# A change to a kernel

A Trainium2 kernel in raw Bass. Each change is traced through the code before it is run; then its result is given, and at the end why.

## The kernel

This version passes the check below. Parts that the changes do not touch are left out, as marked.

~~~python
import math
from contextlib import ExitStack
import numpy as np
import concourse.bass as bass
from concourse import mybir
F32 = mybir.dt.float32
BF16 = mybir.dt.bfloat16
ALU = mybir.AluOpType
ACT = mybir.ActivationFunctionType
AX = mybir.AxisListType
B = 16
L = 4096
D = 64
# ... lines 14 to 16 left out
TILES = 2 * B
NTP = 2 * TP
# ... lines 19 to 24 left out
DH = 16
# ... lines 26 to 39 left out
EARLIER4 = SELECT + TILES
ROUTE_COLUMNS = EARLIER4 + ME * ME
MAXROWS = 3
def after(eng, sem, value):
    if isinstance(value, int) and value <= 0:
        return
    eng.wait_ge(sem, value)
def wait_apart(eng, sem, value, passed):
    if isinstance(value, int):
# ... lines 49 to 52 left out
class Chain:
    def __init__(self, eng, sem, at=0):
        self.eng, self.sem, self.at = eng, sem, at
    def step(self, instruction):
        instruction.then_inc(self.sem, 1)
        self.at = self.at + 1
    def wait(self):
        self.eng.wait_ge(self.sem, self.at)
    def link(self, instruction):
        self.step(instruction)
        self.wait()
def shape_constants():
# ... lines 65 to 87 left out
    at = np.concatenate([steps, np.ones(1, np.float32)]) * np.float32(L - 1)
# ... lines 89 to 95 left out
    one = 0.5 * np.concatenate([np.cos(angle), np.sin(angle[:, 1:BINS - 1])], axis=1)
# ... lines 97 to 103 left out
    route[:, SELECT:SELECT + TILES] = np.kron(np.eye(TILES), np.ones((ME, 1)))
    route[:, EARLIER4:EARLIER4 + ME * ME] = np.tril(np.ones((ME, ME)), -1).ravel()
    return {"c_route": route, "c_ident": np.eye(128, dtype=np.float32), "c_taps": quad, "c_shift": shift, "c_dft": dft, "c_average": average}
def build_tower(nc, x, k64, wout, bout, bg, lq1, lk1, lq2, lk2, ln_gamma, ln_beta,
# ... lines 108 to 111 left out
    NQKVG = 4 * 256
    NW1 = NE * FH
    NM1 = D + ME * MH + ME
    NK64 = NQKVG + NW1 + NM1
    KQ = TILES // 4
    with ExitStack() as ctx:
        def sb(name, shape, dt=F32):
            return ctx.enter_context(nc.sbuf_tensor(name, shape, dt))
        signals = []
        def sem(name):
            signals.append(nc.alloc_semaphore(name=name))
            return signals[-1]
        def end_stages():
            nc.clear_and_free_semaphores(signals)
            signals.clear()
            nc.all_engine_barrier()
        PS = ctx.enter_context(nc.psum_tensor("PS", [128, 8, 512], F32))
        def bank_bf16(k):
            return PS[:, k, :].bitcast(BF16)
        H = sb("H", [128, TILES, D])
        XT = sb("XT", [128, 2, B * NTP], BF16)
        SG = sb("SG", [128, 2, B * NTP])
        ident = sb("ident", [128, 128])
        identb = sb("identb", [128, 128], BF16)
        taps = sb("taps", [128, 4, 128])
        shift = sb("shift", [128, TP])
        dft = sb("dft", [128, 128])
# ... lines 139 to 144 stand in the diff
        LV = sb("LV", [128, 4, DH])
        LS = sb("LS", [128, 8])
        GB = sb("GB", [128, 4])
        st = sb("st", [128, 6, TILES])
        scratch = nc.dram_tensor("parts_scratch", (2, 2, 3, 2, DH, 8, NTP), BF16).ap()
        consts_in = sem("consts_in"); ident_in = sem("ident_in"); windows_in = sem("windows_in"); weights_in = sem("weights_in")
        small_in = sem("small_in")
        windows_zeroed = sem("windows_zeroed"); consts_made = sem("consts_made")
        windows_turned = sem("windows_turned"); windows_copied = sem("windows_copied")
        interpolated = sem("interpolated"); points_ready = sem("points_ready")
        terms_ready = sem("terms_ready"); kernels_ready = sem("kernels_ready")
        spectrum_done = sem("spectrum_done"); squares_ready = sem("squares_ready")
        power_ready = sem("power_ready"); magnitude_ready = sem("magnitude_ready")
        excess_ready = sem("excess_ready"); mask_ready = sem("mask_ready")
        gap_ready = sem("gap_ready"); log_ready = sem("log_ready")
        centered = sem("centered"); csq_ready = sem("csq_ready"); var_ready = sem("var_ready")
        rstd_ready = sem("rstd_ready"); normed = sem("normed"); x1_ready = sem("x1_ready")
        rest_ready = sem("rest_ready"); x2_ready = sem("x2_ready"); x_split = sem("x_split")
        x_turned = sem("x_turned"); xt0_copied = sem("xt0_copied"); xt1_copied = sem("xt1_copied")
        weights_split = sem("weights_split"); gates_done = sem("gates_done"); gates_used = sem("gates_used")
        lam_products = sem("lam_products"); lam_exps = sem("lam_exps"); bout_added = sem("bout_added")
        vec_chain = sem("vec_chain"); act_chain = sem("act_chain"); pool_chain = sem("pool_chain")
        q_done = sem("q_done"); k_done = sem("k_done"); v_done = sem("v_done")
        q_left = sem("q_left"); k_left = sem("k_left")
        q_taken = sem("q_taken"); k_taken = sem("k_taken"); q_second = sem("q_second"); k_second = sem("k_second"); v_copied = sem("v_copied")
        q_parts = sem("q_parts"); k_parts = sem("k_parts")
        q_written = sem("q_written"); k_written = sem("k_written")
        stacks_in = [sem("stacks_in_even"), sem("stacks_in_odd")]
        scores_done = sem("scores_done"); maxes_taken = sem("maxes_taken")
        max_parts = sem("max_parts"); max_turned = sem("max_turned"); max_copied = sem("max_copied")
        max_rows_in = sem("max_rows_in")
        scoresT_done = sem("scoresT_done"); exps_ready = sem("exps_ready")
        quad_done = sem("quad_done"); inv_ready = sem("inv_ready"); quad_scaled = sem("quad_scaled")
        heads_out = sem("heads_out");
# ... lines 179 to 185 stand in the diff
                return one.enter_context(nc.sbuf_tensor(name, shape, dt))
            W = sa("W", [128, TILES, 32])
            SW = sa("SW", [128, KQ, TP])
            TX = sa("TX", [128, 2, KQ, TP])
            TP2 = sa("TP2", [128, 2, KQ, TP])
            TG = sa("TG", [128, 2, KQ, TP])
            SQ = sa("SQ", [128, TILES, D])
            MG = sa("MG", [128, TILES, BINS])
            MZ = sa("MZ", [128, TILES, BINS])
# ... lines 195 to 202 stand in the diff
            @block.sync
            def _(sp):
                sp.wait_ge(windows_zeroed, 1)
                def src(offset, n, width):
                    return bass.AP(tensor=x.tensor, offset=offset, ap=[[HOP, n], [L, B], [1, width]])
                tiles = W[:].rearrange("p (b j) s -> p j b s", j=2)
                for lo, hi in ((0, 112), (112, LAST)):
                    sp.dma_start(tiles[1 + lo:1 + hi, 0, :, 0:TAPS], src(HOP * (1 + lo) - 1, hi - lo, TAPS)).then_inc(windows_in, 16)
                    sp.dma_start(tiles[lo:hi, 1, :, 0:TAPS], src(HOP * (TP + lo) - 1, hi - lo, TAPS)).then_inc(windows_in, 16)
                sp.dma_start(tiles[0:1, 0, :, 1:TAPS], src(0, 1, TAPS - 1)).then_inc(windows_in, 16)
                sp.dma_start(tiles[0:1, 0, :, 0:1], src(0, 1, 1), allow_slow_non_contiguous=True).then_inc(windows_in, 16)
                for half in (0, 64):
                    sp.dma_start(WF[half:half + 64, :], k64).then_inc(weights_in, 16)
                sp.dma_start(WO[:], wout.rearrange("(g p) n -> p g n", g=2)).then_inc(small_in, 16)
                sp.dma_start(BO[:], bass.AP(tensor=bout.tensor, offset=0, ap=[[0, 128], [1, D]])).then_inc(small_in, 16)
                for n, v in enumerate((lq1, lk1, lq2, lk2)):
                    sp.dma_start(LV[:, n, :], bass.AP(tensor=v.tensor, offset=0, ap=[[0, 128], [1, DH]])).then_inc(small_in, 16)
            @block.scalar
            def _(act):
                nc.scalar.preload_act_table_set("natural_log_exp_and_others")
                act.dma_start(ident[:], c_ident).then_inc(ident_in, 16)
                act.dma_start(taps[:], c_taps).then_inc(consts_in, 16)
                act.dma_start(shift[:], c_shift).then_inc(consts_in, 16)
                act.dma_start(dft[:], c_dft).then_inc(consts_in, 16)
                act.dma_start(average[:], c_average).then_inc(consts_in, 16)
                act.dma_start(BG[:], bg.rearrange("(g p) -> p g", g=2), allow_slow_non_contiguous=True).then_inc(small_in, 16)
                for n, v in enumerate((ln_gamma, ln_beta)):
                    act.dma_start(GB[:, n:n + 1], bass.AP(tensor=v.tensor, offset=0, ap=[[0, 4], [1, VH], [1, 1]]), allow_slow_non_contiguous=True).then_inc(small_in, 16)
                chain = Chain(act, act_chain)
                for k in range(2):
# ... lines 233 to 239 stand in the diff
                    part = (slice(None), u, slice(4 * n, 4 * n + 4), slice(None))
                    chain.step(nc.scalar.activation(TG[part], TX[part], ACT.Square, bias=bias[:, 0:1]))
                    chain.step(nc.scalar.activation(TP2[part], TX[part], ACT.Square, bias=bias[:, 1:2]))
                    chain.wait()
                    nc.scalar.activation(TG[part], TG[part], ACT.Exp, scale=-0.5).then_inc(terms_ready, 1)
# ... lines 245 to 250 stand in the diff
                    nc.scalar.activation(MG[:, halves[n], :], SQ[:, halves[n], 0:BINS], ACT.Sqrt).then_inc(magnitude_ready, 1)
                for n in range(2):
                    act.wait_ge(excess_ready, n + 1)
                    nc.scalar.activation(MZ[:, halves[n], :], MZ[:, halves[n], :], ACT.Sigmoid).then_inc(mask_ready, 1)
                nc.scalar.preload_act_table_set("natural_log_exp_and_others")
                for n in range(2):
                    part = (slice(None), halves[n], slice(None))
                    act.wait_ge(gap_ready, n + 1)
                    chain.link(nc.scalar.activation(ML[part], ML[part], ACT.Abs))
                    chain.link(nc.scalar.activation(ML[part], ML[part], ACT.Exp, scale=-1.0))
                    nc.scalar.activation(ML[part], ML[part], ACT.Ln, bias=bias[:, 3:4]).then_inc(log_ready, 1)
                act.wait_ge(lam_products, 2)
                nc.scalar.activation(LS[:, 2:4], LS[:, 0:2], ACT.Exp).then_inc(lam_exps, 1)
                for n in range(2):
                    part = (slice(None), halves[n], slice(None))
                    act.wait_ge(centered, n + 1)
                    nc.scalar.activation(SQ[part], XC[part], ACT.Square).then_inc(csq_ready, 1)
                for n in range(2):
                    act.wait_ge(var_ready, n + 1)
                    chain.link(nc.scalar.activation(st[:, 2, halves[n]], st[:, 1, halves[n]], ACT.Ln, scale=1.0 / D, bias=bias[:, 2:3]))
                    nc.scalar.activation(st[:, 3, halves[n]], st[:, 2, halves[n]], ACT.Exp, scale=-0.5).then_inc(rstd_ready, 1)
                for n in range(2):
                    act.wait_ge(normed, n + 1)
                    nc.scalar.copy(XS[:, halves[n], D:2 * D], XC[:, halves[n], :]).then_inc(x1_ready, 1)
                for n in range(2):
                    act.wait_ge(rest_ready, n + 1)
                    nc.scalar.copy(XS[:, halves[n], 0:D], XC[:, halves[n], :]).then_inc(x2_ready, 1)
                for k in range(4):
                    act.wait_ge(x_turned, k + 1)
                    nc.scalar.copy(XT[:, 0, 1024 * k:1024 * k + 1024], bank_bf16(k)).then_inc(xt0_copied, 1)
            @block.gpsimd
            def _(pool):
                nc.gpsimd.memset(W[:], 0.0).then_inc(windows_zeroed, 1)
                for n, value in enumerate((-0.7, 1.3, EPS, 1.0)):
                    m = nc.gpsimd.memset(bias[:, n:n + 1], value)
                m.then_inc(consts_made, 1)
                pool.wait_ge(ident_in, 16)
# ... lines 288 to 303 stand in the diff
                pe.wait_ge(windows_in, 16 * 6)
                for q in range(KQ):
                    t = nc.tensor.transpose(PS[:, q // 4, 128 * (q % 4):128 * (q % 4) + 128], W[:, 4 * q:4 * q + 4, :], ident[:])
                    if q % 4 == 3:
                        t.then_inc(windows_turned, 1)
                for n in range(2):
                    pe.wait_ge(windows_copied, 2 if n else 1)
                    for u in range(2):
                        value, slope = ((2 + u, 4 + u), (6 + u, u))[n]
                        rhs = SW[:, 4 * n:4 * n + 4, :]
                        nc.tensor.matmul(PS[:, value, :], taps[:, u, :], rhs, start=True, stop=True)
                        nc.tensor.matmul(PS[:, slope, :], taps[:, 2 + u, :], rhs, start=True, stop=True).then_inc(interpolated, 1)
                for q in range(KQ):
                    for u in range(2):
                        pe.wait_ge(kernels_ready, 2 * (q // 4) + u + 1)
                        t = nc.tensor.matmul(PS[:, 2 + q // 2, 128 * (2 * (q % 2) + u):128 * (2 * (q % 2) + u) + 128],
                                             TX[:, u, q, :], dft[:], start=True, stop=True)
                    if q % 2:
                        t.then_inc(spectrum_done, 1)
                pe.wait_ge(consts_made, 2)
                for kind in range(2):
                    for k in range(4):
                        if k % 2 == 0:
                            pe.wait_ge((x2_ready, x_split)[kind], k // 2 + 1)
                        for t in range(8):
                            m = nc.tensor.transpose(bank_bf16(4 * kind + k)[:, 128 * t:128 * t + 128],
# ... lines 330 to 332 left out
            def _(vec):
                chain = Chain(vec, vec_chain)
                vec.wait_ge(weights_in, 32)
                heads = WF[:, 2 * 256:3 * 256].rearrange("p (h v) -> p h v", v=VH)
                chain.link(nc.vector.tensor_reduce(WM8[:], heads, AX.X, ALU.add))
                nc.vector.scalar_tensor_tensor(out=heads, in0=WM8[:].unsqueeze(2).broadcast_to([128, 8, VH]), scalar=-1.0 / VH,
                                               in1=heads, op0=ALU.mult, op1=ALU.add).then_inc(values_centered, 1)
                vec.wait_ge(consts_in, 64)
                sh = shift[:].unsqueeze(1).broadcast_to([128, 4, TP])
                for s, (n, u) in enumerate(((0, 0), (0, 1), (1, 0), (1, 1))):
                    value, slope = ((2 + u, 4 + u), (6 + u, u))[n]
                    part = (slice(None), u, slice(4 * n, 4 * n + 4), slice(None))
                    vec.wait_ge(interpolated, s + 1)
                    chain.link(nc.vector.tensor_tensor(TP2[part], PS[:, slope, :].rearrange("p (q t) -> p q t", q=4), sh, ALU.mult))
                    nc.vector.tensor_tensor(TX[part], PS[:, value, :].rearrange("p (q t) -> p q t", q=4), TP2[part], ALU.add).then_inc(points_ready, 1)
                for s, (n, u) in enumerate(((0, 0), (0, 1), (1, 0), (1, 1))):
                    part = (slice(None), u, slice(4 * n, 4 * n + 4), slice(None))
                    vec.wait_ge(terms_ready, s + 1)
                    nc.vector.tensor_tensor(TX[part], TP2[part], TG[part], ALU.add).then_inc(kernels_ready, 1)
# ... lines 352 to 355 left out
                halves = [slice(0, B), slice(B, TILES)]
# ... lines 357 to 359 left out
                def peak(n):
                    return st[:, 0, halves[n]].unsqueeze(2).broadcast_to([128, B, BINS])
# ... lines 362 to 365 left out
                for n in range(2):
                    part = (slice(None), halves[n], slice(None))
                    vec.wait_ge(mask_ready, n + 1)
                    chain.link(nc.vector.tensor_tensor(MG[part], MG[part], MZ[part], ALU.mult))
                    nc.vector.scalar_tensor_tensor(out=ML[part], in0=peak(n), scalar=-0.9, in1=MG[part], op0=ALU.mult, op1=ALU.add).then_inc(gap_ready, 1)
                    chain.step(nc.vector.scalar_tensor_tensor(out=MZ[part], in0=peak(n), scalar=0.9, in1=MG[part], op0=ALU.mult, op1=ALU.min))
                chain.wait()
                for n in range(2):
                    vec.wait_ge(log_ready, n + 1)
                    chain.step(nc.vector.tensor_tensor(H[:, halves[n], 0:BINS], MZ[:, halves[n], :], ML[:, halves[n], :], ALU.subtract))
                    chain.link(nc.vector.tensor_tensor(H[:, halves[n], BINS:D], MZ[:, halves[n], BINS - 2:0:-1], ML[:, halves[n], BINS - 2:0:-1], ALU.subtract))
                    chain.link(nc.vector.tensor_reduce(st[:, 0, halves[n]], H[:, halves[n], :], AX.X, ALU.add))
                    nc.vector.scalar_tensor_tensor(out=XC[:, halves[n], :], in0=st[:, 0, halves[n]].unsqueeze(2).broadcast_to([128, B, D]), scalar=-1.0 / D,
                                                   in1=H[:, halves[n], :], op0=ALU.mult, op1=ALU.add).then_inc(centered, 1)
# ... lines 380 to 382 left out
                for n in range(2):
                    vec.wait_ge(rstd_ready, n + 1)
                    nc.vector.tensor_tensor(XC[:, halves[n], :], XC[:, halves[n], :], st[:, 3, halves[n]].unsqueeze(2).broadcast_to([128, B, D]), ALU.mult).then_inc(normed, 1)
                for n in range(2):
                    part = (slice(None), halves[n], slice(None))
                    vec.wait_ge(x1_ready, n + 1)
                    nc.vector.tensor_tensor(XC[part], XC[part], XS[:, halves[n], D:2 * D], ALU.subtract).then_inc(rest_ready, 1)
                for n in range(2):
                    part = (slice(None), halves[n], slice(None))
                    vec.wait_ge(x2_ready, n + 1)
                    nc.vector.tensor_tensor(XS[:, halves[n], 2 * D:3 * D], XC[part], XS[:, halves[n], 0:D], ALU.subtract).then_inc(x_split, 1)
                vec.wait_ge(lam_exps, 1)
                chain.link(nc.vector.tensor_tensor(LS[:, 4:5], LS[:, 3:4], LS[:, 2:3], ALU.subtract))
# ... lines 396 to 399 left out
        with ExitStack() as two:
            def sa(name, shape, dt=F32):
                return two.enter_context(nc.sbuf_tensor(name, shape, dt))
# ... lines 403 to 433 left out
            class Signal:
                def __init__(self, i, c):
                    self.n = i * 2 + c if not isinstance(i, int) or i else c
                    self.p = c % 2
                    self.pair = i + c // 2 if not isinstance(i, int) or i or c >= 2 else 0
# ... lines 439 to 442 left out
            def gate_place(n):
                return n % 2, slice(512 * (n // 2), 512 * (n // 2) + 512), PS[:, 2 + n % GATE_BANKS, :]
            def upto(value, most=B):
                return min(value, most) if isinstance(value, int) else value
# ... lines 447 to 456 left out
            def left(eng, ops, t, which, taken, ready):
                eng.wait_ge(taken, t.n + 1)
                ops.tensor_tensor(QR[:, which], QR[:, which], QP[t.p][:, which, 0], ALU.subtract).then_inc(ready, 1)
            def third(eng, ops, t, which, second, ready):
                eng.wait_ge(second, t.n + 1)
                ops.tensor_tensor(QP[t.p][:, which, 2], QR[:, which], QP[t.p][:, which, 1], ALU.subtract).then_inc(ready, 1)
# ... lines 463 to 469 left out
            def _(sp):
                part = 2 * DH * 8 * NTP
# ... lines 472 to 480 left out
                def stack(t, g):
# ... lines 482 to 484 left out
                    heads = slice(8 * g, 8 * g + 8)
                    q0, k0 = scratch[t.p, 0, 0, g].offset, scratch[t.p, 1, 0, g].offset
                    for dst, base, first, reps, pstep, at in ((QS, q0, 0, 3, 0, 0), (QS, q0, 1, 2, 0, 3), (QS, q0, 2, 1, 0, 5),
                                                              (KS, k0, 0, 3, part, 0), (KS, k0, 0, 2, part, 3), (KS, k0, 0, 1, part, 5)):
                        src = bass.AP(tensor=scratch.tensor, offset=base + first * part, ap=[[pstep, reps], [rows, DH], [1, rows]])
# ... lines 490 to 500 left out
                def step(b, front, nxt, tail):
                    if front:
                        park(b.next(2))
                        stack(b.next(2), 0)
                    if nxt:
                        max_rows(b.next(1))
                    if front:
# ... lines 508 to 510 left out
            def _(pe):
                def project_q(t):
                    after(pe, max_copied, t.n - 1)
                    after(pe, q_taken, t.n)
                    for m in range(2):
                        for s in range(3):
                            mm = nc.tensor.matmul(PS[:, 7, NTP * m:NTP * m + NTP], WS[:, s, 128 * m:128 * m + 128],
                                                  XT[:, s // 2, bass.ds(t.n * NTP, NTP)], start=(s == 0), stop=(s == 2))
                    mm.then_inc(q_done, 1)
                def project_k(t):
                    after(pe, h_updated, t.n - 3)
                    after(pe, k_taken, t.n)
                    for m in range(2):
                        for s in range(3):
                            mm = nc.tensor.matmul(PS[:, 6, NTP * m:NTP * m + NTP], WS[:, s, 256 + 128 * m:384 + 128 * m],
                                                  XT[:, s // 2, bass.ds(t.n * NTP, NTP)], start=(s == 0), stop=(s == 2))
                    mm.then_inc(k_done, 1)
                def project_v(t):
                    pe.wait_ge(q_taken, upto(t.n + 2))
                    after(pe, max_copied, t.n)
                    for j in range(2):
                        for s in range(3):
                            mm = nc.tensor.matmul(PS[:, 7, 256 * j:256 * j + 256], XT[:, s // 2, bass.ds(t.n * NTP + TP * j, TP)],
                                                  WS[:, s, 512:768], start=(s == 0), stop=(s == 2))
# ... lines 535 to 583 left out
                def prologue():
# ... lines 585 to 587 left out
                    for n in range(GATES):
# ... lines 589 to 592 left out
                        half, part, bank = gate_place(n)
                        for s in range(3):
                            mm = nc.tensor.matmul(bank, WS[:, s, 768 + 128 * half:896 + 128 * half], XT[:, s // 2, part], start=(s == 0), stop=(s == 2))
# ... lines 596 to 598 left out
                    pe.wait_ge(ones_made, 3)
                    turn_maxes(Signal(0, 0))
                def step(b, front, nxt, tail):
                    for s in range(SH):
                        scores_turned(b, s)
                        if nxt:
                            for head in coming(s)[0:1]:
                                scores(b.next(1), head)
                        if s == SLOT["queries"] and front:
                            project_q(b.next(2))
                        if s == SLOT["keys"] and front:
                            project_k(b.next(2))
                        if s == SLOT["values"] and nxt:
# ... lines 612 to 614 left out
                        if s == SLOT["turn maxima"] and nxt:
# ... lines 616 to 622 left out
                        if nxt:
                            for head in coming(s)[1:]:
                                scores(b.next(1), head)
                def epilogue():
                    last = Signal(0, B - 1)
                    for piece in range(4):
                        values(last, 3, piece)
                    head_variance(last)
                    project_out(last)
                schedule(pe, prologue, step, epilogue)
            @block.scalar
            def _(act):
                chain = Chain(act, act_chain2)
# ... lines 636 to 678 left out
                chain2 = Chain(act, act_logs)
                def prologue():
# ... lines 681 to 685 left out
                    for n in range(GATES):
                        half, part, bank = gate_place(n)
                        act.wait_ge(gates_done, n + 1)
                        nc.scalar.activation(SG[:, half, part], bank, ACT.Sigmoid, bias=BG[:, half:half + 1]).then_inc(gates_used, 1)
# ... lines 690 to 692 left out
                def step(b, front, nxt, tail):
                    for s in range(SH):
# ... lines 695 to 697 left out
                        if s == SLOT["queries copied"] and front:
                            q_take(b.next(2))
                        if s == SLOT["keys copied"] and front:
                            k_take(b.next(2))
                        if s == SLOT["queries second"] and front:
                            second(b.next(2), 0, q_left, q_second)
                        if s == SLOT["keys second"] and front:
# ... lines 705 to 707 left out
                        if s == SLOT["values copied"] and nxt:
# ... lines 709 to 715 left out
                        if s == SLOT["maxima copied"] and nxt:
# ... lines 717 to 719 left out
                def epilogue():
                    last = Signal(0, B - 1)
                    inverse(last, 2)
                    inverse(last, 3)
                    head_squares(last)
                    head_rstd(last)
                schedule(act, prologue, step, epilogue)
            @block.vector
            def _(vec):
                chain = Chain(vec, max_chain)
                def flat(a):
                    return a[:].rearrange("p g t -> p (g t)")
                def head_norm(t):
# ... lines 733 to 735 left out
                    vec.wait_ge(head_normed, t.n + 1)
                    after(vec, wout_done, t.n)
                    if isinstance(t.n, int) and t.n == 0:
                        vec.wait_ge(gates_used, GATES)
                    nc.vector.scalar_tensor_tensor(out=U[:], in0=Y[:], scalar=GB[:, 3:4], in1=SG[:, :, bass.ds(t.n * NTP, NTP)], op0=ALU.add, op1=ALU.mult).then_inc(gated, 1)
                def take_max(t, s):
                    vec.wait_ge(scores_done, t.n * 16 + (s + 1))
                    nc.vector.tensor_reduce(NM[:, s, :], PS[:, s % 2, :].rearrange("p (j k) -> p j k", j=2)[:, :, 0:NT], AX.X, ALU.max, negate=True).then_inc(maxes_taken, 1)
                def split_max(t):
                    vec.wait_ge(maxes_taken, t.n * 16 + 16)
                    after(vec, max_turned, t.n)
                    nm = NM[:].rearrange("p h j -> p j h")
                    chain.at = t.n * 3
                    chain.link(nc.vector.tensor_copy(NP[:, :, 0, :], nm))
                    chain.link(nc.vector.tensor_tensor(NR[:], nm, NP[:, :, 0, :], ALU.subtract))
                    chain.link(nc.vector.tensor_copy(NP[:, :, 1, :], NR[:]))
                    nc.vector.tensor_tensor(NP[:, :, 2, :], NR[:], NP[:, :, 1, :], ALU.subtract).then_inc(max_parts, 1)
                def scale_quad(t, q):
                    vec.wait_ge(inv_ready, t.n * 4 + (q + 1))
                    after(vec, heads_out, t.n * 2 + (q // 2 - 1))
                    av = PS[:, 4 + q % 2, 0:NTP]
                    if q % 2 == 0:
                        ins = nc.vector.tensor_tensor(AH[:, q, :], av, IN[q % 2][:], ALU.mult)
                    else:
                        ins = nc.vector.scalar_tensor_tensor(out=AH[:, q, :], in0=av, scalar=LS[:, 5:6], in1=IN[q % 2][:], op0=ALU.mult, op1=ALU.mult)
# ... lines 761 to 766 stand in the diff
                    split(vec, nc.vector, Signal(0, 0))
                    split(vec, nc.vector, Signal(0, 1))
                    for s in range(SH):
                        take_max(Signal(0, 0), s)
                    split_max(Signal(0, 0))
                def step(b, front, nxt, tail):
                    for s in range(SH):
                        if nxt:
                            for head in coming(s):
                                take_max(b.next(1), head)
                        if s == SLOT["scale 2"] and tail:
                            scale_quad(b.next(-1), 2)
                        if s == SLOT["scale 3"] and tail:
                            scale_quad(b.next(-1), 3)
                        if s == NEXT_SLOTS - 1 and nxt:
                            split_max(b.next(1))
                        if s == SLOT["scale 0"]:
                            scale_quad(b, 0)
                        if s == SLOT["head norm"] and tail:
                            head_norm(b.next(-1))
                        if s == SLOT["scale 1"]:
                            scale_quad(b, 1)
                        if s == SLOT["residual"] and tail:
                            update(b.next(-1))
                def epilogue():
                    last = Signal(0, B - 1)
                    scale_quad(last, 2)
                    scale_quad(last, 3)
                    head_norm(last)
                    update(last)
                schedule(vec, prologue, step, epilogue)
            @block.gpsimd
            def _(pool):
                def prologue():
# ... lines 801 to 806 stand in the diff
                    nc.gpsimd.tensor_tensor(O[:, g, :], AH[:, 2 * g, :], AH[:, 2 * g + 1, :], ALU.add).then_inc(heads_out, 1)
# ... lines 808 to 816 stand in the diff
        def sl(name, shape, dt=F32):
            return late.enter_context(nc.sbuf_tensor(name, shape, dt))
        XN = sl("XN", [128, TILES, D])
        XR = sl("XR", [128, TILES, D])
        SQ2 = sl("SQ2", [128, TILES, D])
        XS2 = sl("XS2", [128, TILES, 3 * D], BF16)
        W2 = sl("W2", [128, NE, D])
        RT = sl("RT", [128, ROUTE_COLUMNS])
        WR8 = sl("WR8", [D, NE])
        BR8 = sl("BR8", [B, NE])
        B1 = sl("B1", [NE, FH])
        B2 = sl("B2", [NE, D])
        GA = sl("GA", [128, 2, D])
        route_in = sem("route_in")
        QUARTERS = 4
        QT = TILES // QUARTERS
        def quarter(n):
            return slice(QT * n, QT * n + QT)
        def across(column, width):
            return column.unsqueeze(2).broadcast_to([128, QT, width])
        class Norm:
            def __init__(self, name, src, dst):
                self.src, self.dst = src, dst
                self.centered, self.squared, self.summed = sem(name + "_centered"), sem(name + "_squared"), sem(name + "_summed")
                self.rstd, self.done, self.chain = sem(name + "_rstd"), sem(name + "_done"), sem(name + "_chain")
                self.logs = sem(name + "_logs")
            def vector(self, before=None):
                src, dst = self.src, self.dst
                chain = Chain(nc.vector, self.chain)
                for n in range(QUARTERS):
# ... lines 847 to 849 left out
                    nc.vector.scalar_tensor_tensor(out=dst[:, quarter(n), :], in0=across(st[:, 0, quarter(n)], D), scalar=-1.0 / D,
                                                   in1=src[:, quarter(n), :], op0=ALU.mult, op1=ALU.add).then_inc(self.centered, 1)
# ... lines 852 to 857 left out
            def scalar(self):
                chain = Chain(nc.scalar, self.logs)
                for n in range(QUARTERS):
                    nc.scalar.wait_ge(self.centered, n + 1)
# ... lines 862 to 866 left out
        class Turn:
# ... lines 868 to 872 left out
            def vector(self):
                for n in range(QUARTERS):
                    nc.vector.wait_ge(self.first, n + 1)
                    nc.vector.tensor_tensor(self.rest[:, quarter(n), :], self.src[:, quarter(n), :], XS2[:, quarter(n), D:2 * D], ALU.subtract).then_inc(self.left, 1)
# ... lines 877 to 880 left out
            def pool(self):
                for n in range(QUARTERS):
                    nc.gpsimd.wait_ge(self.second, n + 1)
                    nc.gpsimd.tensor_tensor(XS2[:, quarter(n), 2 * D:3 * D], self.rest[:, quarter(n), :], XS2[:, quarter(n), 0:D], ALU.subtract).then_inc(self.third, 1)
            def scalar(self, normed):
                for n in range(QUARTERS):
                    nc.scalar.wait_ge(normed, n + 1)
                    nc.scalar.copy(XS2[:, quarter(n), D:2 * D], self.src[:, quarter(n), :]).then_inc(self.first, 1)
                for n in range(QUARTERS):
                    nc.scalar.wait_ge(self.left, n + 1)
                    nc.scalar.copy(XS2[:, quarter(n), 0:D], self.rest[:, quarter(n), :]).then_inc(self.second, 1)
            def scalar_copies(self, quarters=range(QUARTERS)):
                for n in quarters:
                    nc.scalar.wait_ge(self.turned[0], n + 1)
                    nc.scalar.copy(XT[:, 0, 1024 * n:1024 * n + 1024], bank_bf16(n)).then_inc(self.copied0, 1)
# ... lines 896 to 907 left out
        RC = sl("RC", [B, 16])
# ... lines 909 to 912 left out
        fnorm = Norm("fnorm", H, XN)
# ... lines 914 to 922 left out
        with nc.Block("routing") as blk:
# ... lines 924 to 951 left out
            def _(pe):
                pe.wait_ge(route_in, 16 * 8)
                for t in range(TILES):
# ... lines 955 to 958 left out
                    mm = nc.tensor.matmul(PS[0:D, 7, 0:B], XN[0:rows, t, :], RT[0:rows, B - 1 - b:2 * B - 1 - b], start=(t == 0), stop=(t == TILES - 1))
# ... lines 960 to 983 left out
            def _(vec):
# ... lines 985 to 987 left out
                c = Chain(vec, route_steps)
# ... lines 989 to 993 left out
                v.tensor_scalar(R[:, 1, :], R[:, 0, :], RC[:, 0:1], None, ALU.subtract).then_inc(logits_shifted, 1)
# ... lines 995 to 1004 left out
                v.tensor_scalar(R[:, 4, :], R[:, 9, :], RC[:, 4:5], None, ALU.subtract).then_inc(weights_shifted, 1)
# ... lines 1006 to 1011 left out
                others = w.unsqueeze(1).broadcast_to([B, NE, NE])
                own = w.unsqueeze(2).broadcast_to([B, NE, NE])
# ... lines 1014 to 1024 left out
                v.tensor_tensor(RC[:, 8:9], RC[:, 7:8], RC[:, 6:7], ALU.subtract).then_inc(top_gap, 1)
# ... lines 1026 to 1034 left out
                for s in range(2):
# ... lines 1036 to 1038 left out
                    last = v.tensor_scalar(R4[:, :, 2 + s], diag, RC[:, 12:13], None, ALU.mult)
                    if s == 0:
                        c.link(last)
                    else:
                        last.then_inc(choice_ready, 1)
                vec.wait_ge(choice_turned, 1)
                c.link(v.tensor_copy(OT[:].rearrange("e s b -> e (s b)"), PS[0:NE, 3, 0:3 * B]))
                v.tensor_tensor(BE[:], B2[:].unsqueeze(1).broadcast_to([NE, B, D]), OT[:, 2, :].unsqueeze(2).broadcast_to([NE, B, D]), ALU.mult).then_inc(one_hots_copied, 1)
# ... lines 1047 to 1052 left out
                for n in range(2):
                    vec.wait_ge(b2_done, n + 1)
                    for j in range(2):
                        tiles = slice(B * n, B * n + B)
# ... lines 1057 to 1059 left out
        with ExitStack() as three:
            def sa(name, shape, dt=F32):
                return three.enter_context(nc.sbuf_tensor(name, shape, dt))
# ... lines 1063 to 1078 left out
            def pick(eng, copy, passed, s, n, w):
# ... lines 1080 to 1082 left out
                copy(P1[:, w, s], WS[:, :, bass.ds(e * FH + NQKVG, FH)]).then_inc(picked[s], 1)
                copy(P2[:, w, s, :], W2[:, bass.ds(e, 1), :].rearrange("p e d -> p (e d)")).then_inc(picked[s], 1)
            with nc.Block("ffn") as blk:
# ... lines 1086 to 1108 left out
                def _(act):
# ... lines 1110 to 1115 left out
                    def step(n, c):
                        gelu(n + 1, (c + 1) % 2)
                        if c < B - PICKS + 1:
                            pick(act, nc.scalar.copy, act_passed, 1, n + PICKS - 1, (c + PICKS - 1) % PICKS)
                    for n in range(PICKS - 1):
                        pick(act, nc.scalar.copy, act_passed, 1, n, n)
# ... lines 1122 to 1124 left out
                def _(vec):
                    chain = Chain(vec, mix_chain)
# ... lines 1127 to 1143 left out
        anorm = Norm("anorm", H, XN)
# ... lines 1145 to 1148 left out
        with ExitStack() as four:
            def sa(name, shape, dt=F32):
                return four.enter_context(nc.sbuf_tensor(name, shape, dt))
# ... lines 1152 to 1183 left out
            with nc.Block("linear_attention") as blk:
                @blk.gpsimd
                def _(pool):
# ... lines 1187 to 1190 left out
                    nc.gpsimd.tensor_tensor(H[:], H[:], GA[:, 1, :].unsqueeze(1).broadcast_to([128, TILES, D]), ALU.add).then_inc(beta_added, 1)
                    for n in range(QUARTERS):
                        pool.wait_ge(onorm.done, n + 1)
                        xr = XR[:, quarter(n), :]
                        nc.gpsimd.tensor_tensor(xr, xr, GA[:, 0, :].unsqueeze(1).broadcast_to([128, QT, D]), ALU.mult).then_inc(gamma_times, 1)
# ... lines 1196 to 1296 left out
                def _(act):
# ... lines 1298 to 1308 left out
                    def copy_turned(n):
                        act.wait_ge(kt_turned, n + 1)
                        after(act, context_done, n)
                        nc.scalar.copy(KT[:, 0, :], PS[:, 4, 0:128])
                        nc.scalar.copy(KT[0:LAST, 1, :], PS[0:LAST, 4, 128:256]).then_inc(kt_copied, 1)
                        act.wait_ge(qf_turned, n + 1)
                        after(act, agg_done, n)
                        nc.scalar.copy(QF[:], PS[:, 5, 0:NTP]).then_inc(qf_copied, 1)
                    def copy_attended(n):
                        act.wait_ge(agg_done, n + 1)
                        after(act, proj_done, n)
                        nc.scalar.copy(AG[:], PS[:, 6, 0:NTP]).then_inc(agg_copied, 1)
# ... lines 1321 to 1337 left out
                def _(vec):
                    onorm.vector()
                    def add_ffn(n):
                        vec.wait_ge(beta_added, 1)
                        vec.wait_ge(gamma_times, n + 1)
                        nc.vector.tensor_tensor(H[:, quarter(n), :], H[:, quarter(n), :], XR[:, quarter(n), :], ALU.add).then_inc(residual_added, 1)
                        vec.wait_ge(residual_added, n + 1)
                    anorm.vector(add_ffn)
                    kchain = Chain(vec, ka_chain)
                    qchain = Chain(vec, qa_chain)
                    def queries(n, p):
# ... lines 1349 to 1352 left out
                        qchain.link(nc.vector.tensor_tensor(QB[:], half, AR[:, 0, :].unsqueeze(1).broadcast_to([128, 2, 128]), ALU.add))
                        groups = QB[:].rearrange("p j (g k) -> p (j g) k", k=LK)
                        qchain.link(nc.vector.tensor_reduce(QM[:, 0, :], groups, AX.X, ALU.max))
                        nc.vector.tensor_tensor(groups, groups, QM[:, 0, :].unsqueeze(2).broadcast_to([128, 32, LK]), ALU.subtract).then_inc(qshift_ready, 1)
                    def divide_queries(n, p):
# ... lines 1358 to 1361 left out
                        nc.vector.tensor_tensor(egroups, egroups, QM[:, 2, :].unsqueeze(2).broadcast_to([128, 32, LK]), ALU.mult).then_inc(qsoft_ready, 1)
# ... lines 1363 to 1368 left out
                    def values(n, p):
# ... lines 1370 to 1372 left out
                        nc.vector.tensor_tensor(VT[p][:], half, AR[:, 1, :].unsqueeze(1).broadcast_to([128, 2, 128]), ALU.add).then_inc(vt_ready, 1)
# ... lines 1374 to 1392 left out
        mnorm = Norm("mnorm", H, XN)
        mturn = Turn("mturn", XN, SQ2)
        M1 = NQKVG + NW1
        GATE = M1 + D + ME * MH
        GROUPS = 1 + ME
        with ExitStack() as five:
            def sa(name, shape, dt=F32):
                return five.enter_context(nc.sbuf_tensor(name, shape, dt))
# ... lines 1401 to 1413 left out
            ZL = sa("ZL", [128, TILES, ME])
            G1 = sa("G1", [128, TILES, ME])
            G2 = sa("G2", [128, TILES, ME])
            GQ = sa("GQ", [128, 2, TILES, ME, ME])
            GS = sa("GS", [128, 6, TILES])
            G5 = sa("G5", [128, TILES, GROUPS])
# ... lines 1420 to 1431 left out
            with nc.Block("experts") as blk:
                @blk.gpsimd
                def _(pool):
# ... lines 1435 to 1440 left out
                    chain = Chain(pool, bias_chain)
# ... lines 1442 to 1444 left out
                    chain.link(g.tensor_tensor(OBR[:], OB[:], OB1[:], ALU.subtract))
                    chain.link(g.tensor_copy(OB2[:], OBR[:]))
                    chain.link(g.tensor_tensor(OB3[:], OBR[:], OB2[:], ALU.subtract))
                    for part, row in ((OB1, 0), (OB2, 1), (OB3, 2)):
                        chain.link(g.tensor_scalar(part[:], part[:], ident[0:3, row:row + 1], None, ALU.mult))
# ... lines 1450 to 1452 left out
                def _(sp):
# ... lines 1454 to 1468 left out
                    with sp.Fori(0, B) as i:
                        wait_apart(sp, token_ready, i + 1, sp_passed)
                        for j, lo, hi in ((0, 0, TP), (1, 0, 112), (1, 112, LAST)):
                            dst = bass.AP(tensor=out.tensor, offset=i * (NT * D) + D * (TP * j + lo), ap=[[D, hi - lo], [1, D]])
                            sp.dma_start(dst, H[lo:hi, bass.ds(i * 2 + j, 1), :].rearrange("p a f -> p (a f)")).then_inc(out_written, 16)
                    sp.wait_ge(out_written, 16 * 3 * B)
                @blk.tensor
                def _(pe):
# ... lines 1477 to 1480 left out
                    for t in range(TILES):
                        for s in range(3):
                            mm = nc.tensor.matmul(PS[:, 7, ME * t:ME * t + ME], XT[:, s // 2, TP * t:TP * t + TP], WS[:, s, GATE:GATE + ME], start=(s == 0), stop=(s == 2))
# ... lines 1484 to 1486 left out
                    def first(n):
                        for g in range(GROUPS):
# ... lines 1489 to 1491 left out
                            for s in range(3):
                                mm = nc.tensor.matmul(place(g), WS[:, s, column:column + 128], XT[:, s // 2, bass.ds(n * NTP, NTP)], start=(s == 0), stop=(s == 2))
# ... lines 1494 to 1502 left out
                    def third(n):
                        after(pe, weighted, n)
                        if isinstance(n, int) and n == 0:
# ... lines 1506 to 1509 left out
                        for j in range(2):
                            tokens = slice(TP * j, TP * j + TP)
# ... lines 1512 to 1563 left out
                def _(vec):
                    def add_attention(n):
                        vec.wait_ge(back_in[n], 16)
                        nc.vector.tensor_tensor(H[:, quarter(n), :], H[:, quarter(n), :], XR[:, quarter(n), :], ALU.add).then_inc(attention_added, 1)
# ... lines 1568 to 1571 left out
                    c = Chain(vec, gate_steps)
                    v = nc.vector
                    def each(column):
                        return column.unsqueeze(2).broadcast_to([128, TILES, ME])
                    vec.wait_ge(logits_done, 1)
                    vec.wait_ge(m_weights_in, 16 * 13)
                    c.link(v.tensor_tensor(ZL[:], PS[:, 7, 0:TILES * ME].rearrange("p (t e) -> p t e", e=ME), GBB[:].unsqueeze(1).broadcast_to([128, TILES, ME]), ALU.add))
                    c.link(v.tensor_reduce(GS[:, 0, :], ZL[:], AX.X, ALU.max))
                    v.tensor_tensor(ZL[:], ZL[:], each(GS[:, 0, :]), ALU.subtract).then_inc(gates_shifted, 1)
# ... lines 1581 to 1584 left out
                    others = G1[:].unsqueeze(2).broadcast_to([128, TILES, ME, ME])
                    own = G1[:].unsqueeze(3).broadcast_to([128, TILES, ME, ME])
                    earlier = RT[:, EARLIER4:EARLIER4 + ME * ME].rearrange("p (e j) -> p e j", e=ME).unsqueeze(1).broadcast_to([128, TILES, ME, ME])
# ... lines 1588 to 1595 left out
                    v.tensor_tensor(GS[:, 3, :], GS[:, 2, :], GS[:, 1, :], ALU.subtract).then_inc(gates_gap, 1)
# ... lines 1597 to 1603 left out
                    def combine(n):
# ... lines 1605 to 1607 left out
                        nc.vector.tensor_tensor(WM[:], y, G5[:, bass.ds(n * 2, 2), :].unsqueeze(3).broadcast_to([128, 2, GROUPS, D]), ALU.mult).then_inc(weighted, 1)
# ... lines 1609 to 1611 left out
                        h = H[:, bass.ds(n * 2, 2), :]
# ... lines 1613 to 1646 left out
~~~

## The check

Each version is built for the chip and then run in the instruction-level simulator with its race detector on. The run must end, and the outputs must be finite and agree with the reference within bounds. A version can fail by a data race, a semaphore race, a deadlock, NaN or inf, wrong values, a read of memory that it has not written, or a refusal by the build. The simulator fills memory that was never written with NaN and refuses most reads of bytes that still belong to an earlier tile. The race detector takes semaphore waits and drains, with what follows from them, as order. Queue order serves between TensorE's matmuls and transposes, except in the row-tile case below; on another engine it does not order a compute instruction's write after an earlier compute instruction's read, whatever the distance. It also counts as data races, when nothing orders them, two engines on one PSUM bank and 32-partition quadrant, reads included; two matmuls from different row tiles of one tiling mode into one bank and quadrant; and two Pool instructions in which different Q7 cores both read or both write the same 16 partitions, the cores being counted from each operand's start partition. A wait on an engine's compute instruction covers its earlier compute instructions. Most reads of SBUF or PSUM bytes last written under another tensor's name are refused, padding included.

## Change 1, to the kernel above

~~~diff
--- before.py
+++ after.py
@@ -139,6 +139,8 @@
         average = sb("average", [128, 128])
         bias = sb("bias", [128, 8])
         WS = sb("WS", [128, 3, NK64], BF16)
+        WF = sb("WF", [128, NK64])
+        WR = sb("WR", [128, NK64])
         WO = sb("WO", [128, 2, D])
         BO = sb("BO", [128, D])
         BG = sb("BG", [128, 2])
@@ -179,7 +181,7 @@
         squares_taken = sem("squares_taken"); var_done = sem("var_done"); hrstd_ready = sem("hrstd_ready")
         head_normed = sem("head_normed"); gated = sem("gated"); wout_done = sem("wout_done")
         h_updated = sem("h_updated"); act_chain2 = sem("act_chain2"); act_logs = sem("act_logs")
-        max_chain = sem("max_chain"); ones_made = sem("ones_made")
+        max_chain = sem("max_chain"); ones_made = sem("ones_made"); late_weights = sem("late_weights")
         one = ExitStack()
         with one:
             def sa(name, shape, dt=F32):
@@ -195,8 +197,6 @@
             ML = sa("ML", [128, TILES, BINS])
             XC = sa("XC", [128, TILES, D])
             XS = sa("XS", [128, TILES, 3 * D], BF16)
-            WF = sa("WF", [128, NK64])
-            WR = sa("WR", [128, NK64])
             WM8 = sa("WM8", [128, 8])
             values_centered = sem("values_centered"); weights_first = sem("weights_first")
             block = one.enter_context(nc.Block("front"))
@@ -233,7 +233,7 @@
                     act.wait_ge(windows_turned, k + 1)
                     nc.scalar.copy(SW[:, 4 * k:4 * k + 4, :], PS[:, k, :].rearrange("p (q t) -> p q t", q=4)).then_inc(windows_copied, 1)
                 act.wait_ge(values_centered, 1)
-                nc.scalar.copy(WS[:, 0, :], WF[:]).then_inc(weights_first, 1)
+                nc.scalar.copy(WS[:, 0, 0:NQKVG], WF[:, 0:NQKVG]).then_inc(weights_first, 1)
                 act.wait_ge(consts_made, 1)
                 for s, (n, u) in enumerate(((0, 0), (0, 1), (1, 0), (1, 1))):
                     act.wait_ge(points_ready, s + 1)
@@ -245,6 +245,7 @@
                 for k in range(4):
                     act.wait_ge(spectrum_done, k + 1)
                     nc.scalar.activation(SQ[:, 8 * k:8 * k + 8, :], PS[:, 2 + k, :].rearrange("p (t f) -> p t f", t=8), ACT.Square).then_inc(squares_ready, 1)
+                nc.scalar.copy(WS[:, 0, NQKVG:NK64], WF[:, NQKVG:NK64]).then_inc(weights_first, 1)
                 halves = [slice(0, B), slice(B, TILES)]
                 for n in range(2):
                     act.wait_ge(power_ready, n + 1)
@@ -288,16 +289,15 @@
                 nc.gpsimd.tensor_copy(identb[:], ident[:]).then_inc(consts_made, 1)
                 chain = Chain(pool, pool_chain)
                 pool.wait_ge(weights_first, 1)
-                chain.link(nc.gpsimd.tensor_tensor(WR[:], WF[:], WS[:, 0, :], ALU.subtract))
-                chain.link(nc.gpsimd.tensor_copy(WS[:, 1, :], WR[:]))
-                nc.gpsimd.tensor_tensor(WS[0:64, 2, :], WR[0:64, :], WS[0:64, 1, :], ALU.subtract).then_inc(weights_split, 1)
+                part = slice(0, NQKVG)
+                chain.link(nc.gpsimd.tensor_tensor(WR[:, part], WF[:, part], WS[:, 0, part], ALU.subtract))
+                chain.link(nc.gpsimd.tensor_copy(WS[:, 1, part], WR[:, part]))
+                nc.gpsimd.tensor_tensor(WS[0:64, 2, part], WR[0:64, part], WS[0:64, 1, part], ALU.subtract).then_inc(weights_split, 1)
                 pool.wait_ge(weights_split, 1)
-                nc.gpsimd.tensor_copy(WS[64:128, 2, :], WS[64:128, 0, :]).then_inc(weights_split, 1)
+                nc.gpsimd.tensor_copy(WS[64:128, 2, part], WS[64:128, 0, part]).then_inc(weights_split, 1)
                 pool.wait_ge(weights_split, 2)
                 pool.wait_ge(small_in, 16 * 9)
-                pool.wait_ge(centered, 2)
                 chain.step(nc.gpsimd.tensor_scalar(GB[:, 2:4], GB[:, 0:2], 1.0 - LAMBDA_INIT, None, ALU.mult))
-                nc.gpsimd.tensor_tensor(H[:], H[:], BO[:].unsqueeze(1).broadcast_to([128, TILES, D]), ALU.add).then_inc(bout_added, 1)
             @block.tensor
             def _(pe):
                 pe.wait_ge(ident_in, 16); pe.wait_ge(consts_in, 64)
@@ -761,6 +761,8 @@
                     ins.then_inc(quad_scaled, 1)
                 def update(t):
                     vec.wait_ge(wout_done, t.n + 1)
+                    if isinstance(t.n, int) and t.n == 0:
+                        vec.wait_ge(bout_added, 4)
                     h = H[:, bass.ds(t.n * 2, 2), :]
                     nc.vector.tensor_tensor(h, PS[:, 6, 0:2 * D].rearrange("p (j f) -> p j f", j=2), h, ALU.add).then_inc(h_updated, 1)
                 def prologue():
@@ -801,6 +803,19 @@
                     for n, where in enumerate((ones[:], *(KS[p][STACK:STACK + MAXROWS, :, :] for p in range(2)))):
                         nc.gpsimd.memset(where, 1.0).then_inc(ones_made, 1)
                         pool.wait_ge(ones_made, n + 1)
+                def add_bout():
+                    for n in range(4):
+                        h = H[:, 8 * n:8 * n + 8, :]
+                        nc.gpsimd.tensor_tensor(h, h, BO[:].unsqueeze(1).broadcast_to([128, 8, D]), ALU.add).then_inc(bout_added, 1)
+                def split_later_weights():
+                    last = Chain(pool, late_weights)
+                    width = (NK64 - NQKVG) // 4
+                    for n in range(4):
+                        part = slice(NQKVG + width * n, NQKVG + width * n + width)
+                        last.link(nc.gpsimd.tensor_tensor(WR[:, part], WF[:, part], WS[:, 0, part], ALU.subtract))
+                        last.link(nc.gpsimd.tensor_copy(WS[:, 1, part], WR[:, part]))
+                        last.link(nc.gpsimd.tensor_tensor(WS[0:64, 2, part], WR[0:64, part], WS[0:64, 1, part], ALU.subtract))
+                        last.link(nc.gpsimd.tensor_copy(WS[64:128, 2, part], WS[64:128, 0, part]))
                 def join(t, g):
                     pool.wait_ge(quad_scaled, t.n * 4 + (2 * g + 2))
                     after(pool, head_normed, t.n)
@@ -808,9 +823,13 @@
                 def step(b, front, nxt, tail):
                     if front:
                         split(pool, nc.gpsimd, b.next(2))
+                    if front and isinstance(b.n, int) and b.n == 0:
+                        add_bout()
                     if tail:
                         join(b.next(-1), 1)
                     join(b, 0)
+                    if not front and nxt:
+                        split_later_weights()
                 schedule(pool, prologue, step, lambda: join(Signal(0, B - 1), 1))
         end_stages()
         late = ctx.enter_context(ExitStack())
~~~

### Trace

1. Hunks in order.
 - WF and WR become outer tensors `[128, NK64]` fp32.
 - A semaphore `late_weights` is added.
 - WF and WR leave the front scope.
 - ScalarE's first WS copy shrinks to columns 0:NQKVG.
 - A second ScalarE copy covers NQKVG:NK64 after the squares, again incrementing `weights_first`.
 - Pool's front split is limited to 0:NQKVG. `wait_ge(centered, 2)` and the H += BO add go.
 - VectorE's `update` gains `wait_ge(bout_added, 4)` at n = 0.
 - Pool gains `add_bout` (four H pieces) and `split_later_weights` (four column pieces), with their calls in `step`.

2. Space. The front stage holds the same tensors as before, so its total is unchanged. Later stages carry 8·NK64 more bytes per partition. NE, FH and MH are on lines left out, so the total cannot be formed. A bound does exist. The front stage held 14·NK64 bytes for WS, WF and WR, plus H 8 KiB, XT 16, SG 32, W and SW 8, TX/TP2/TG 24, SQ, XC and XS 28, and MG/MZ/ML over 12. That is about 128 KiB, and it fitted the roughly 208 KiB the Trainium skill gives on its SBUF page, so NK64 is at most near 5,800. With heads of ordinary size, 8·NK64 is 20 to 30 KiB. The later stages drop the front's 73 KiB or so; the late set XN, XR, SQ2, XS2, W2 is about 38 KiB before its stage buffers. No printed line shows an overflow, though a risk stays.

3. Do the weights reach ScalarE before both copies? `vec.wait_ge(weights_in, 32)` precedes the head centering, which increments `values_centered`. ScalarE waits `values_centered, 1` before the first copy and sits later in the same stream at the second. Both DMA halves (2×16 = 32) are therefore complete for all columns. The centering writes WF 512:768, inside the first part. Closed.

4. Can `weights_first` be met by the wrong increment? Pool waits for 1. The two increments come from ScalarE, the second many instructions after the first, and the skill calls ScalarE's queue strict FIFO. The value 1 is reached by the first copy, the only one covering 0:1024. Pool then reads only `part = slice(0, NQKVG)`. The second copy writes WS[:, 0, 1024:], disjoint from Pool's WS[:, 1, 0:1024] and WS[·, 2, 0:1024]. No race there.

5. Front split by hand. link makes `pool_chain` 1, then 2. The third instruction raises `weights_split` to 1 and is waited; the fourth raises it to 2 and is waited. Each Pool instruction is followed by a completion wait, which covers the skill's warning that successive Pool instructions are no barrier between Q7 cores. The GB scaling step depends on `small_in` at 144. DMAs on it: WO 1, BO 1, LV 4, BG 1, GB 2, making 9, so 144 is the full count. GB does not involve `centered`; that removed wait guarded only the removed H add.

6. Where does H += BO land now? Pool's `add_bout` runs if `front and isinstance(b.n, int) and b.n == 0`. Is step 0 traced with an integer? Step 0 has no tail while later ones do, so Python flags require it to be emitted statically. `head_norm` already tests `isinstance(t.n, int) and t.n == 0` for the tail of step 1. Signal with i = 0 gives n = c, an integer. So `add_bout` is emitted once, with n = 0..3 covering tiles 0:8, 8:16, 16:24, 24:32. Total increments 4.

7. Does anything touch H at the same time? In the front, VectorE wrote H and read it for the sum and the centering. The stage-two scope opens after the front Block's end; the H accesses stand behind it too. In stage two the printed access to H is `update`. Its first call, in step 1, waits `bout_added, 4`, a completion of all four pieces. That call touches tiles 0:2. Call n = 7 touches 14:16 and the last, n = 15, touches 30:32; these follow the same VectorE wait. The pieces are disjoint among themselves, and each in-place Pool add keeps equal start partitions. BO was loaded and waited for in the front.

8. Would the new wait hang? Pool in step 0 does split(2), then add_bout, then join(0, 0). split(2) waits on projections that PE and ScalarE issue in their step 0. VectorE in step 0 does take_max(1), scale_quad(0, 0), split_max(1) and scale_quad(0, 1), with no update. `update(0)` belongs to step 1, after Pool's additions in program order. The additions wait on nothing from VectorE's step 1. No cycle closes.

9. `split_later_weights` runs at `not front and nxt`. With B = 16: step 13 has front true (15 < 16); step 14 has front false, nxt true; step 15 has neither. Exactly one call, statically emitted since its flags differ from the loop's. The chain starts at 0 on its own semaphore and runs 4 per piece: 4, 8, 12, 16. Each link waits at once, including the last. First piece: WR from WF − WS0, WS1 from WR, WS2 low half from WR − WS1, WS2 high half from WS0. The order matches the old full-width recipe.

10. Does width cover every column? NK64 − NQKVG = NE·FH + 64 + ME·MH + ME. The name EARLIER4 with ME·ME columns points to ME = 4, so the second group is divisible by 4; NE·FH would need to be as well, which any even sizes give. The constants are left out. A remainder would leave a few gate columns unwritten, but that is unlikely.

11. Who reads the late columns first? In stage two TensorE reads WS 0:256, 256:512, 512:768 and 768:1024 for the gates, all below 1024. The FFN pick at `e * FH + NQKVG` and the experts' GATE columns come after `end_stages()` with its barrier. WF and WR keep their names and bytes, so Pool's reads in stage two find the same tensors. WS0's late part was written by ScalarE in the front Block, ahead of that Block's end.

12. Operand legality: the added Pool work is SBUF only, in the shapes already used for split and bias. ScalarE's extra Copy stays in the active table set, since the skill says cheap functions are in every set. The 16 extra waits delay join(14, 1) but depend only on Pool itself.

13. Weighing: no ordering fault follows from the printed lines. Remaining doubt lies in unseen sizes (SBUF, divisibility) and the unprinted schedule. The riskiest new access is Pool's in-place add on H beside VectorE's update, closed by `vec.wait_ge(bout_added, 4)`. The forecast is that the version passes.

Verdict before the run: it passes the check (chance of passing: 84 in 100).

### Result

The version passed the check. It also gave the right result on a Trainium2 chip.

## Why change 1 passed

A near version failed with a data race:

~~~text
RaceCondition: Serialization hazard (Pool instruction with Q7 core 4 reading SBUF partitions 64-79 then Pool instruction with Q7 core 0 reading SBUF partitions 64-79): the earlier instruction is Pool instruction #10 and engine Pool is only synchronized with Pool instructions through #5 when the current instruction issues; two Q7 cores both reading, or both writing, the same 16 SBUF partitions at the same time can corrupt data and hang the Pool engine (seen on trn2 hardware). Make the Pool engine wait for the earlier instruction's completion before it issues the current one.
Earlier instruction:
[cut]
~~~

From that version to this one:

~~~diff
--- before.py
+++ after.py
@@ -291,8 +291,10 @@
                 pool.wait_ge(weights_first, 1)
                 part = slice(0, NQKVG)
-                nc.gpsimd.tensor_copy(WS[64:128, 2, part], WS[64:128, 0, part]).then_inc(weights_split, 1)
                 chain.link(nc.gpsimd.tensor_tensor(WR[:, part], WF[:, part], WS[:, 0, part], ALU.subtract))
                 chain.link(nc.gpsimd.tensor_copy(WS[:, 1, part], WR[:, part]))
                 nc.gpsimd.tensor_tensor(WS[0:64, 2, part], WR[0:64, part], WS[0:64, 1, part], ALU.subtract).then_inc(weights_split, 1)
+                pool.wait_ge(weights_split, 1)
+                nc.gpsimd.tensor_copy(WS[64:128, 2, part], WS[64:128, 0, part]).then_inc(weights_split, 1)
+                pool.wait_ge(weights_split, 2)
                 pool.wait_ge(small_in, 16 * 9)
                 chain.step(nc.gpsimd.tensor_scalar(GB[:, 2:4], GB[:, 0:2], 1.0 - LAMBDA_INIT, None, ALU.mult))
@@ -811,8 +813,8 @@
                     for n in range(4):
                         part = slice(NQKVG + width * n, NQKVG + width * n + width)
-                        nc.gpsimd.tensor_copy(WS[64:128, 2, part], WS[64:128, 0, part])
                         last.link(nc.gpsimd.tensor_tensor(WR[:, part], WF[:, part], WS[:, 0, part], ALU.subtract))
                         last.link(nc.gpsimd.tensor_copy(WS[:, 1, part], WR[:, part]))
                         last.link(nc.gpsimd.tensor_tensor(WS[0:64, 2, part], WR[0:64, part], WS[0:64, 1, part], ALU.subtract))
+                        last.link(nc.gpsimd.tensor_copy(WS[64:128, 2, part], WS[64:128, 0, part]))
                 def join(t, g):
                     pool.wait_ge(quad_scaled, t.n * 4 + (2 * g + 2))
~~~

The easiest place to break is the Pool copy that starts at partition 64, `nc.gpsimd.tensor_copy(WS[64:128, 2, part], WS[64:128, 0, part])`. Q7 cores are counted from the operand's start, so core 0 handles partitions 64-79 there. In an instruction starting at partition 0, core 4 does. Two cores reading the same 16 partitions need a completion wait or an explicit drain between them; that rule is in the message and the check's text.

The near version issued this copy right after `pool.wait_ge(weights_first, 1)`. The message has core 4 first, then core 0. Likely the earlier instruction is `nc.gpsimd.tensor_copy(identb[:], ident[:])`. The wait on `weights_first` reaches back, through ScalarE, `windows_turned`, `windows_in` and `windows_zeroed`, only to the memset of W. If that is #5, the four bias memsets are #6 to #9 and the ident copy is #10, as the message says.

In the passing version the links on full-width work come first. `pool.wait_ge(weights_split, 1)` then stands before the copy and `pool.wait_ge(weights_split, 2)` after it. In `split_later_weights`, the copy comes last, behind three links, and is linked itself. The near order there, an unwaited copy followed by a full-width read, has the same weakness, but the message does not reach it. H is kept right by `vec.wait_ge(bout_added, 4)`.

The trace in hindsight. The forecast was right. Step 5 decided it: it found a completion wait after each of the four split instructions. It tied those waits to the skill's stale-read warning and not to the change of start partition, from 0 to 64, that the near run exposes; step 9 counted the later links the same way. 

Recounted: `small_in` 9×16 = 144, late links 4×4 = 16, `bout_added` 4.

Steps 6, 8 and 9 rest on the left-out `schedule`; step 2 on unseen sizes; step 10 on a guessed ME. The result settles that the space fits, that the schedule ends and that outputs stay within bounds.

To carry over. When Pool instructions are reordered or split so that operands start at different partitions, map Q7 cores from each start and require a completion wait or an explicit drain between any two instructions whose different cores both read, or both write, the same 16 partitions, even in unrelated tensors.
